# A change to a kernel

A Trainium2 kernel in raw Bass. Each change is traced through the code before it is run; then its result is given, and at the end why.

## The inputs

The reference program's inputs, by name, type and shape:

~~~text
x: float32 [32, 128, 128]
ctx_1024: float32 [32, 77, 128]
mask_BxSxS2_ik0: int32 [32, 128, 77]
mask_1x1xSxS2_ik0: int32 [1, 1, 128, 77]
L0_xattn_Wq: float32 [128, 1024]
L0_xattn_Wk: float32 [128, 1024]
L0_xattn_Wv: float32 [128, 1024]
L0_xattn_Wo: float32 [1024, 128]
L0_ffn_kernel: float32 [128, 128]
L0_ffn_bias: float32 [128]
L0_ffn_a: float32 [128, 16]
L0_ffn_b: float32 [16, 128]
L1_xattn_Wq_w: float32 [128, 128]
L1_xattn_Wq_b: float32 [128]
L1_xattn_Wk_w: float32 [128, 128]
L1_xattn_Wk_b: float32 [128]
L1_xattn_Wv_w: float32 [128, 128]
L1_xattn_Wv_b: float32 [128]
L1_xattn_Wo_w: float32 [128, 128]
L1_xattn_Wo_b: float32 [128]
L1_ffn_w_gate: float32 [512, 128]
L1_ffn_w_up: float32 [512, 128]
L1_ffn_w_down: float32 [128, 512]
~~~

## The kernel

This version passes the check below. Parts that the changes do not touch are left out, as marked.

~~~python
import math
from contextlib import ExitStack
import numpy as np
import concourse.bass as bass
from concourse import mybir
ALU = mybir.AluOpType
ACT = mybir.ActivationFunctionType
F32 = mybir.dt.float32
BF16 = mybir.dt.bfloat16
F32R = mybir.dt.float32r
I32 = mybir.dt.int32
AX = mybir.AxisListType.X
R_ADD = bass.bass_isa.ReduceOp.add
R_MAX = bass.bass_isa.ReduceOp.max
B, S, D, KL = 32, 128, 128, 77
PAIRS = B // 2
# ... lines 17 to 19 left out
FF = 512
EPS = 1e-5
MASKED = -float(2 ** 30)
MAGIC = 1.5 * 2.0 ** 23
# ... lines 24 to 64 left out
class Steps:
    def __init__(self, engine, sem):
        self.engine, self.sem, self.n, self.base = engine, sem, 0, 0
    def did(self, instruction):
        self.n += 1
        return instruction.then_inc(self.sem, 1)
    def wait(self):
        self.engine.wait_ge(self.sem, self.base + self.n)
    def link(self, instruction):
        self.did(instruction)
        self.wait()
    def enter(self, i, first, per):
        self.before, self.per = self.n, per
# ... lines 78 to 82 left out
    sb = lambda name, shape, dt: ctx.enter_context(nc.sbuf_tensor(name, shape, dt))
# ... lines 84 to 103 left out
class FfnWeights:
    def __init__(self, nc, ctx, t):
        sb = lambda name, shape, dt: ctx.enter_context(nc.sbuf_tensor("f0_" + name, shape, dt))
# ... lines 107 to 109 left out
        self.row_max, self.turned, self.lora_sbuf, self.lora_done, self.ready = (
            ctx.enter_context(nc.semaphore("f0_" + n))
            for n in ("row_max", "turned", "lora_sbuf", "lora_done", "w_ready"))
    def row_maxima(self, dve):
        dve.wait_ge(self.t["later_in"], self.t["later_all"])
        self.nc.vector.tensor_reduce(self.w_max[:], self.t["f0"]["w"][:], AX, ALU.max,
                                     apply_absolute_value=True).then_inc(self.row_max, 1)
    def quantise(self, dve, steps, bank):
# ... lines 118 to 121 left out
        steps.wait()
# ... lines 123 to 127 left out
    def add_lora(self, dve, steps, bank):
        w = self.t["f0"]["w"]
        steps.wait()
        dve.wait_ge(self.lora_done, 1)
        self.nc.vector.tensor_tensor(w[:], bank[:, 2 * D:3 * D], w[:], ALU.add).then_inc(self.ready, 1)
    def turn(self, pe, bank):
        tensor, ident = self.nc.tensor, self.t["ident"]
        pe.wait_ge(self.row_max, 1)
        tensor.transpose(bank[:, 0:D], self.w_max[:].broadcast_to([D, D]), ident[:])
        tensor.transpose(bank[0:16, D:2 * D], self.t["f0"]["lora_a"][:], ident[:]).then_inc(self.turned, 1)
# ... lines 138 to 141 left out
class Layer1Start:
    def __init__(self, nc, ctx, t):
        sb = lambda name, shape, dt: ctx.enter_context(nc.sbuf_tensor("s1_" + name, shape, dt))
        sem = lambda name: ctx.enter_context(nc.semaphore("s1_" + name))
# ... lines 146 to 149 left out
        self.st6, self.mv = sb("st6", [S, 2, 6], F32), sb("mv", [S, 2, 2], F32)
        self.var, self.rstd = sb("var", [S, 2], F32), sb("rstd", [S, 2], F32)
        self.xhat = sb("xhat", [S, 2, D], F32)
        self.masks_ready, self.stats_ready, self.rstd_ready, self.xhat_ready, self.bias_added, self.turned = (
            sem(n) for n in ("masks_ready", "stats_ready", "rstd_ready", "xhat_ready", "bias_added", "turned"))
    def masks(self, dve, steps):
        vector, am, kept = self.nc.vector, self.am, self.kept
        dve.wait_ge(self.t["later_in"], self.t["later_all"])
        steps.link(vector.memset(am[:], 0.0))
        steps.did(vector.memset(self.ampad[:], MASKED))
        steps.link(vector.tensor_scalar(am[:, 0:KL], self.t["a1"]["mask"][:], 0.0, MASKED, ALU.is_equal, ALU.mult))
        steps.did(vector.tensor_copy(self.ampad[:, 0:KL], am[:, 0:KL]))
        steps.link(vector.tensor_reduce(kept[:], am[:, 0:KL], AX, ALU.max))
        steps.link(vector.tensor_scalar(kept[:], kept[:], -1.0, float(np.float32(1) / np.sqrt(np.float32(DK1))),
                                        ALU.is_ge, ALU.mult))
        vector.tensor_scalar(self.kept_row[:], self.t["ident"][:], 0.0, kept[:, 0:1], ALU.mult, ALU.add).then_inc(
            self.masks_ready, 1)
    def statistics(self, steps, p):
        vector = self.nc.vector
        for j in range(2):
            steps.did(vector.bn_stats(self.st6[:, j, :], self.t["x"][:, 2 * p + j, :]))
        steps.wait()
        steps.did(vector.memset(self.var[:], EPS))
        for j in range(2):
            steps.did(vector.bn_aggr(self.mv[:, j, :], self.st6[:, j, :]))
        steps.wait()
        vector.tensor_scalar(self.var[:], self.mv[:, :, 1], EPS, None, ALU.add).then_inc(self.stats_ready, 1)
    def deviation(self, pool, p):
        pool.wait_ge(self.stats_ready, p + 1)
        self.nc.gpsimd.tensor_tensor(self.rstd[:], self.var[:], self.t["minus_half"][:, 0:2], ALU.pow).then_inc(
            self.rstd_ready, 1)
    def rows(self, dve, steps, p):
        dve.wait_ge(self.rstd_ready, p + 1)
        dve.wait_ge(self.turned, p)
        for j in range(2):
            last = self.nc.vector.tensor_scalar(self.xhat[:, j, :], self.t["x"][:, 2 * p + j, :], self.mv[:, j, 0:1],
                                                self.rstd[:, j:j + 1], ALU.subtract, ALU.mult)
            if j == 0:
                steps.did(last)
        last.then_inc(self.xhat_ready, 1)
    def bias(self, pool, p, bias, ready):
        pool.wait_ge(*ready)
        pool.wait_ge(self.xhat_ready, p + 1)
        rows = self.t["x"][:, bass.ds(2 * p, 2), :]
        self.nc.gpsimd.tensor_tensor(rows, rows, bias[:].broadcast_to([S, 2, D]), ALU.add).then_inc(self.bias_added, 1)
class LastFfnFront:
    G = 4
    def __init__(self, nc, ctx, t):
        sb = lambda name, shape, dt: ctx.enter_context(nc.sbuf_tensor("f1_" + name, shape, dt))
        sem = lambda name: ctx.enter_context(nc.semaphore("f1_" + name))
        G, NC = self.G, FF // 128
        self.nc, self.t, self.w_in = nc, t, t["f1"]
        self.w_q = [sb(n, [128, NC, 128], BF16) for n in ("wg_q", "wu_q", "wd_q")]
        self.wT = [sb(n, [128, NC, 128], BF16) for n in ("wgT", "wuT", "wdT")]
        self.w_abs, self.w_mean, self.w_inv = (sb(n, [128, 3], F32) for n in ("w_abs", "w_mean", "w_inv"))
        self.down_step = sb("down_step", [128, 1], F32)
        self.plus_magic, self.minus_magic = sb("plus_magic", [128, 1, 1], F32), sb("minus_magic", [128, 1], F32)
        self.st6, self.mv = sb("st6", [S, G, 6], F32), sb("mv", [S, G, 2], F32)
        self.var, self.rstd = sb("var", [S, G], F32), sb("rstd", [S, G, 1], F32)
        self.xhat = sb("xhat", [S, G, D], F32)
# ... lines 210 to 215 stand in the diff
            sem(n) for n in ("stats_ready", "rstd_ready", "scale_ready", "xt_ready", "x_turned", "xqT_ready", "steps_ready"))
    def weight_sum(self, dve, steps, n):
        dve.wait_ge(self.t["later_in"], self.t["later_all"])
        last = self.nc.vector.tensor_reduce(self.w_abs[:, n:n + 1], self.w_in[n][:].rearrange("p c d -> p (c d)"), AX,
                                            ALU.add, apply_absolute_value=True)
        if n < 2:
            steps.did(last)
        else:
            last.then_inc(self.w_sums, 1)
    def magic(self, pool):
        self.nc.gpsimd.memset(self.plus_magic[:], MAGIC).then_inc(self.magic_set, 1)
        self.nc.gpsimd.memset(self.minus_magic[:], -MAGIC).then_inc(self.magic_set, 1)
# ... lines 228 to 233 left out
    def weight_steps(self, dve, steps, bank):
        vector = self.nc.vector
        dve.wait_ge(self.w_means, 1)
        vector.tensor_reduce(self.w_mean[:], bank[:, 0:3 * D].rearrange("p (n d) -> p n d", d=D), AX,
                             ALU.add).then_inc(self.means_read, 1)
        dve.wait_ge(self.means_read, 1)
        steps.link(vector.tensor_scalar(self.w_mean[:], self.w_mean[:], 1.0 / (FF * D), 1e-5, ALU.mult, ALU.max))
        steps.did(vector.tensor_scalar(self.down_step[:], self.w_mean[:, 2:3], 1.0 / 127.0, None, ALU.mult))
        steps.link(vector.reciprocal(self.w_inv[:], self.w_mean[:]))
    def quantise_weight(self, steps, n):
        vector, w = self.nc.vector, self.w_in[n]
        steps.link(vector.tensor_scalar(w[:], w[:], self.w_inv[:, n:n + 1], MAGIC, ALU.mult, ALU.add))
        steps.link(vector.tensor_scalar(w[:], w[:], MAGIC, 1.0, ALU.subtract, ALU.min))
# ... lines 247 to 259 left out
    def gather(self, steps, g, some):
        for j in some:
            steps.did(self.nc.vector.bn_stats(self.st6[:, j, :], self.t["x"][:, self.G * g + j, :]))
    def aggregate(self, steps):
        vector = self.nc.vector
        steps.wait()
        steps.did(vector.memset(self.var[:], EPS))
        for j in range(self.G):
            steps.did(vector.bn_aggr(self.mv[:, j, :], self.st6[:, j, :]))
    def variances(self, steps):
        vector = self.nc.vector
        steps.wait()
        vector.tensor_scalar(self.var[:], self.mv[:, :, 1], EPS, None, ALU.add).then_inc(self.stats_ready, 1)
    def inverse_deviation(self, pool, g):
        pool.wait_ge(self.stats_ready, g + 1)
        self.nc.gpsimd.tensor_tensor(self.rstd[:, :, 0], self.var[:], self.t["minus_half"][:, 0:self.G], ALU.pow).then_inc(
            self.rstd_ready, 1)
    def normalised_rows(self, dve, steps, g):
        dve.wait_ge(self.rstd_ready, g + 1)
        if not isinstance(g, int) or g > 0:
            dve.wait_ge(self.xt_ready, g)
        for j in range(self.G):
            steps.did(self.nc.vector.tensor_scalar(self.xhat[:, j, :], self.t["x"][:, self.G * g + j, :], self.mv[:, j, 0:1],
                                                   self.rstd[:, j, :], ALU.subtract, ALU.mult))
    def row_maxima(self, steps):
        steps.wait()
        steps.did(self.nc.vector.tensor_reduce(self.x_max[:], self.xhat[:], AX, ALU.max, apply_absolute_value=True))
    def row_steps(self, steps, g):
        vector = self.nc.vector
        steps.wait()
        steps.link(vector.tensor_scalar(self.step[:], self.x_max[:], 1e-5, 1.0 / 127.0, ALU.max, ALU.mult))
        vector.reciprocal(self.x_scale[:, :, 0], self.step[:]).then_inc(self.scale_ready, 1)
        steps.did(vector.tensor_copy(self.x_step[:, bass.ds(self.G * g, self.G)], self.step[:]))
    def weighted_steps(self, steps, lo, hi):
        vector, part = self.nc.vector, slice(lo, hi)
        steps.wait()
        vector.tensor_scalar(self.g_step[:, part], self.x_step[:, part], self.w_mean[:, 0:1], None, ALU.mult)
        vector.tensor_scalar(self.u_step[:, part], self.x_step[:, part], self.w_mean[:, 1:2], None,
                             ALU.mult).then_inc(self.steps_ready, 1)
    def round_rows(self, act, g, some):
        act.wait_ge(self.scale_ready, g + 1)
        for j in some:
            last = self.nc.scalar.activation(self.xt[:, j, :], self.xhat[:, j, :], ACT.Identity, bias=self.plus_magic[:, 0, :],
                                             scale=self.x_scale[:, j, :])
        if j == self.G - 1:
            last.then_inc(self.xt_ready, 1)
    def rows(self, pe, g, bank):
        pe.wait_ge(self.xt_ready, g + 1)
# ... lines 308 to 310 left out
    def rows_in(self, act, g, bank):
        act.wait_ge(self.x_turned, g + 1)
        self.nc.scalar.activation(self.xqT[:, bass.ds(self.G * g, self.G), :], bank[:].rearrange("p (j s) -> p j s", s=S),
                                  ACT.Identity, bias=self.minus_magic[:, 0:1]).then_inc(self.xqT_ready, 1)
def layer0_attention(nc, ctx, t):
    sb = lambda name, shape, dt: ctx.enter_context(nc.sbuf_tensor("a0_" + name, shape, dt))
    sem = lambda name: ctx.enter_context(nc.semaphore("a0_" + name))
# ... lines 318 to 325 left out
    xhat = sb("xhat", [S, 2, D], F32)
# ... lines 327 to 346 left out
    mv = sb("mv", [S, 2, 2], F32)
    kept = sb("kept", [S, 2], F32)
    var = sb("var", [S, 2], F32)
    rstd = sb("rstd", [S, 2], F32)
    scale = sb("scale", [S, 2], F32)
# ... lines 352 to 355 left out
    bank = t["bank"]
    pa, ps, po = bank[0:2], bank[2:5], bank[5:8]
    first_weights_in, weights_in, inputs_in = sem("first_weights_in"), sem("weights_in"), [sem(f"inputs_in{i}") for i in range(2)]
    WEIGHTS = 16 * 4
    x_first_in, x_in = sem("x_first_in"), sem("x_in")
    setup = sem("setup")
    stats_ready, rstd_ready, xhat_ready = sem("stats_ready"), sem("rstd_ready"), sem("xhat_ready")
    a_full, a_free = [sem(f"a_full{i}") for i in range(2)], [sem(f"a_free{i}") for i in range(2)]
    s_full, s_free = [sem(f"s_full{i}") for i in range(3)], [sem(f"s_free{i}") for i in range(3)]
    values_full, normalised, turned_full, turned_in, out_full, out_added = (
        sem(n) for n in ("values_full", "normalised", "turned_full", "turned_in", "out_full", "out_added"))
    roped, k_roped, cast_done, half_done = sem("roped"), sem("k_roped"), sem("cast_done"), sem("half_done")
    weights_split, values_split, hi_ready, ctx_ready = (sem(n) for n in ("weights_split", "values_split", "hi_ready", "ctx_ready"))
    dve_step, pool_step = sem("dve_step"), sem("pool_step")
# ... lines 370 to 388 left out
    def pairs_loop(engine, slot, steps=None, per=0):
# ... lines 390 to 415 left out
    def sync(sp, second):
        def load(p, P):
            sp.dma_start(ctx_in[P][:], t["ctx"][bass.ds(2 * p, 2)].rearrange("b k d -> k b d")).then_inc(inputs_in[P], 16)
            sp.dma_start(mask_in[P][:], t["mask0"][bass.ds(2 * p, 2)].rearrange("b s k -> s b k")).then_inc(inputs_in[P], 16)
        load(0, 0)
        for dst, src in ((wq[:], t["Wq0"]), (rope[:], t["c_rope"])):
            sp.dma_start(dst, src).then_inc(first_weights_in, 16)
        for dst, src in ((wk[:], t["Wk0"]), (wv[:], t["Wv0"]), (wo[:], t["Wo0"].rearrange("(t p) n -> p t n", p=128)), (fold_w[:], t["c_fold0"])):
            sp.dma_start(dst, src).then_inc(weights_in, 16)
        load(1, 1)
        for i in range(1, X_CHUNKS):
            sp.dma_start(*x_chunk(i)).then_inc(x_in, 16)
        for dst, src in t["later_loads"]:
            sp.dma_start(dst, src).then_inc(t["later_in"], 16)
# ... lines 430 to 432 left out
        def load_next(p, P):
            if isinstance(p, int) and p + 2 >= PAIRS:
                return
            sp.wait_ge(a_free[0], a_count(p, TURN) + 1)
            load(p + 2, P)
        pairs_loop(sp, slot)
    def gpsimd(pool, second):
        steps = Steps(pool, pool_step)
# ... lines 441 to 445 left out
        def pre(p):
            pool.wait_ge(stats_ready, p + 1)
            nc.gpsimd.tensor_tensor(rstd[:], var[:], t["minus_half"][:, 0:2], ALU.pow).then_inc(rstd_ready, 1)
        def rope_turn(p, P, k):
# ... lines 450 to 453 left out
            nc.gpsimd.tensor_tensor(qr[P][:, 2 * k:2 * k + 2, :, :].rearrange("p t j s -> p (t j) s"), sv, tv,
                                    ALU.add).then_inc(roped, 1)
        def rope_keys(p, P, k):
# ... lines 457 to 461 left out
            nc.gpsimd.tensor_tensor(kr[P][:, lo:hi, :, :].rearrange("p t j s -> p (t j s)"), k_straight[k % 2][:, 0:n * KL],
                                    k_turned[k % 2][:, 0:n * KL], ALU.add).then_inc(k_roped, 1)
# ... lines 464 to 483 left out
    def vector(dve, second):
        steps = Steps(dve, dve_step)
        def masks(p, P):
            dve.wait_ge(inputs_in[P], 32 * (p // 2) + 32 if isinstance(p, int) else (p - P) * 16 + 32)
            steps.link(nc.vector.tensor_scalar(am[P][:, :, 0:KL], mask_in[P][:], 0.0, MASKED, ALU.is_equal, ALU.mult))
            steps.did(nc.vector.tensor_reduce(kept[:], am[P][:, :, 0:KL], AX, ALU.max))
        def statistics(p):
            for j in range(2):
                steps.did(nc.vector.bn_stats(st6[:, j, :], x[:, 2 * p + j, :]))
            steps.wait()
# ... lines 494 to 496 left out
            steps.wait()
            nc.vector.tensor_scalar(var[:], mv[:, :, 1], EPS, None, ALU.add).then_inc(stats_ready, 1)
        def normalised_rows(p):
            steps.wait()
            dve.wait_ge(rstd_ready, p + 1)
            for j in range(2):
                steps.did(nc.vector.tensor_scalar(scale[:, j:j + 1], kept[:, j:j + 1], -1.0, rstd[:, j:j + 1],
                                                  ALU.is_ge, ALU.mult))
            steps.wait()
            for j in range(2):
                last = nc.vector.tensor_scalar(xhat[:, j, :], x[:, 2 * p + j, :], mv[:, j, 0:1], scale[:, j:j + 1],
                                               ALU.subtract, ALU.mult)
                if j == 0:
                    steps.did(last)
            last.then_inc(xhat_ready, 1)
        def split_turned(p, P):
            dve.wait_ge(hi_ready, p + 1)
            nc.vector.tensor_tensor(xT_lo[:], pa[0][:, 0:2 * S], xT_hi[:].bitcast(F32), ALU.subtract).then_inc(a_free[0], 1)
            nc.vector.tensor_tensor(ctxT_lo[P][:], ctxT[:], ctxT_hi[P][:].bitcast(F32), ALU.subtract).then_inc(ctx_ready, 1)
# ... lines 516 to 537 left out
        def rope_last_keys(p, P):
# ... lines 539 to 550 left out
            nc.vector.tensor_tensor(kr[P][:, lo:hi, :, :].rearrange("p t j s -> p (t j s)"), pv,
                                    k_straight[0][:, 0:n * KL], ALU.subtract).then_inc(a_free[bk], 1)
        def maxima(b, P, j):
            for m in range(3):
# ... lines 555 to 561 left out
                nc.vector.tensor_reduce(rows, ps[bk][:, 0:n * KL].rearrange("p (h k) -> p h k", k=KL),
                                        AX, ALU.max).then_inc(s_free[bk], 1)
        def normalise(b):
# ... lines 565 to 567 left out
            nc.vector.tensor_tensor(out_n[:, 0:12, :].rearrange("p (r h) d -> p r h d", r=2), pv[:, :, :, 0:DK0],
                                    rec[:, 0:12, :].rearrange("p (r h) a -> p r h a", r=2).broadcast_to([S, 2, 6, DK0]),
                                    ALU.mult).then_inc(normalised, 1)
# ... lines 571 to 573 left out
            nc.vector.tensor_tensor(out_n[:, 12:16, :], pv[:, :, 0:DK0], rec[:, 12:16, :].broadcast_to([S, 4, DK0]),
                                    ALU.mult).then_inc(normalised, 1)
        def residual(b):
            dve.wait_ge(out_full, b + 1)
            nc.vector.tensor_tensor(x[:, b, :], po[2][:, 0:D], x[:, b, :], ALU.add).then_inc(out_added, 1)
# ... lines 579 to 584 left out
        nc.vector.tensor_tensor(wq_lo[:], wq[:], wq_hi[:].bitcast(F32), ALU.subtract).then_inc(weights_split, 1)
# ... lines 586 to 590 left out
        nc.vector.tensor_tensor(wv_lo[:], wv[:], wv_hi[:].bitcast(F32), ALU.subtract).then_inc(values_split, 1)
# ... lines 592 to 744 left out
    def tensor(pe, second):
        def transposes(p, P):
            pe.wait_ge(xhat_ready, p + 1)
# ... lines 748 to 866 left out
        def slot(b, p, P, j, more):
            first = isinstance(b, int) and b == 0
            if j == 0:
# ... lines 870 to 872 left out
                if last_pair(p):
                    pe.wait_ge(a_free[0], 6 * PAIRS)
# ... lines 875 to 928 left out
def layer1_attention(nc, ctx, t):
    sb = lambda name, shape, dt: ctx.enter_context(nc.sbuf_tensor("a1_" + name, shape, dt))
    sem = lambda name: ctx.enter_context(nc.semaphore("a1_" + name))
    x, bank = t["x"], t["bank"]
# ... lines 933 to 937 left out
    kept_all, xhat = part(spent["wq"], 0, [128, 2, S]), part(spent["wq"], 256, [S, 2, D])
# ... lines 939 to 951 left out
    st6, mv = sb("st6", [S, 2, 6], F32), sb("mv", [S, 2, 2], F32)
    var, rstd = sb("var", [S, 2], F32), sb("rstd", [S, 2], F32)
    w0, bias0, ffn_ready = t["f0"]["w"], t["f0"]["bias"], t["ffn_weights"].ready
# ... lines 955 to 957 left out
    inputs_in = [sem(f"inputs_in{i}") for i in range(2)]
    setup, mask_turned, fold_set = (sem(n) for n in ("setup", "mask_turned", "fold_set"))
    stats_ready, rstd_ready, xhat_ready, bias_added = (sem(n) for n in ("stats_ready", "rstd_ready", "xhat_ready", "bias_added"))
    a_turned, qk_full, values_full = sem("a_turned"), sem("qk_full"), sem("values_full")
    turned_in, ctx_repeated, q_ready, k_ready, vals_in = (
        sem(n) for n in ("turned_in", "ctx_repeated", "q_ready", "k_ready", "vals_in"))
    x_full, s_full, s_free = ([sem(f"{n}{i}") for i in range(3)] for n in ("x_full", "s_full", "s_free"))
    m_full, fold_ready, maxima_ready, half_done = sem("m_full"), sem("fold_ready"), sem("maxima_ready"), sem("half_done")
    vals_ready = sem("vals_ready")
    keys_ready, cast_done = [sem(f"keys_ready{j}") for j in range(2)], [sem(f"cast_done{j}") for j in range(2)]
    o_full, o_free = [sem(f"o_full{i}") for i in range(2)], [sem(f"o_free{i}") for i in range(2)]
    dve_step, pool_step = sem("dve_step"), sem("pool_step")
    t["second_free"] = o_free
    f_xT_ready, f_product, f_done = (sem(n) for n in ("f_xT_ready", "f_product", "f_done"))
# ... lines 972 to 979 left out
    def pairs_loop(engine, slot, steps=None, per=0):
# ... lines 981 to 983 left out
        with engine.Fori(2, PAIRS // 2 - 1) as i:
# ... lines 985 to 989 left out
        if steps:
            steps.leave(PAIRS // 2 - 3)
        for p in (PAIRS - 2, PAIRS - 1):
            for j in range(2):
                slot(2 * p + j, p, p % 2, j, p < PAIRS - 1, p // 2 - 1, p // 2 - 2)
    def more_pre(p):
        return not (isinstance(p, int) and p + 2 >= PAIRS)
    def pair(p, n):
        return isinstance(p, int) and p == n
    def spread(engine, P, j):
        engine.tensor_tensor(
            keys[P][:, j, 0:512].rearrange("p (h k) -> p h k", k=KM),
            k1[:, j:j + 1, 0:KM].broadcast_to([D, 8, KM]),
            BLK.rearrange("p (h a) -> p h a", a=1).broadcast_to([D, 8, KM]), ALU.mult)
        return engine.tensor_tensor(
            keys[P][:, j, 512:640].rearrange("p (h k) -> p h k", k=RPAD)[:, :, 0:KR],
            k1[:, j:j + 1, KM:KL].broadcast_to([D, 8, KR]),
# ... lines 1007 to 1012 stand in the diff
        def load(p, P):
            sp.dma_start(ctx_in[P][:], t["ctx"][bass.ds(2 * p, 2)].rearrange("b k d -> k b d")).then_inc(inputs_in[P], 16)
        def slot(b, p, P, j, more, g, prev):
            if j == 0 and more and not (isinstance(p, int) and p + 2 >= PAIRS):
                sp.wait_ge(turned_in, p + 1)
                load(p + 2, P)
        sp.wait_ge(masks_ready, 1)
        load(0, 0)
        load(1, 1)
        pairs_loop(sp, slot)
        yield
    def gpsimd(pool, third):
        steps = Steps(pool, pool_step)
# ... lines 1026 to 1037 left out
        def deviation(p):
            pool.wait_ge(stats_ready, p + 1)
            nc.gpsimd.tensor_tensor(rstd[:], var[:], t["minus_half"][:, 0:2], ALU.pow).then_inc(rstd_ready, 1)
        def out_bias(p):
            pool.wait_ge(setup, 3)
            pool.wait_ge(xhat_ready, p + 1)
            rows = x[:, bass.ds(2 * p, 2), :]
            nc.gpsimd.tensor_tensor(rows, rows, bo[:].broadcast_to([S, 2, D]), ALU.add).then_inc(bias_added, 1)
# ... lines 1046 to 1049 left out
        def spread_values(p, P):
            pool.wait_ge(vals_in, p + 1)
            for j in range(2):
                steps.did(nc.gpsimd.tensor_tensor(
                    vals[P][:, j, 0, :, 0:DK1].rearrange("p (t e) d -> p t e d", e=2),
                    vtmp[:, j, 0, :].rearrange("p (t e d) -> p t e d", e=2, d=DK1),
                    HALF.rearrange("p (a e b) -> p a e b", a=1, b=1).broadcast_to([128, 8, 2, DK1]), ALU.mult))
                last = nc.gpsimd.tensor_tensor(
                    vals[P][:, j, 1, :, 0:DK1].rearrange("p (r h) d -> p r h d", r=2),
                    vtmp[:, j, 1, :].rearrange("p (r h d) -> p r h d", r=2, d=DK1),
                    EIGHTH.rearrange("p (a h b) -> p a h b", a=1, b=1).broadcast_to([128, 2, 8, DK1]), ALU.mult)
                last.then_inc(vals_ready, 1)
        def ffn_bias(p):
            start.bias(pool, p, bias0, (setup, 3))
# ... lines 1064 to 1072 left out
        def slot(b, p, P, j, more, g, prev):
            if turn(P, j, g, 2):
                front.inverse_deviation(pool, g)
# ... lines 1076 to 1086 left out
        yield
    def vector(dve, third):
        steps = Steps(dve, dve_step)
        def statistics(p):
            dve.wait_ge(fold_set, 1)
            dve.wait_ge(f_done, p + 1)
            for j in range(2):
                steps.did(nc.vector.bn_stats(st6[:, j, :], x[:, 2 * p + j, :]))
            steps.wait()
            steps.did(nc.vector.memset(var[:], EPS))
            for j in range(2):
                steps.did(nc.vector.bn_aggr(mv[:, j, :], st6[:, j, :]))
            steps.wait()
            nc.vector.tensor_scalar(var[:], mv[:, :, 1], EPS, None, ALU.add).then_inc(stats_ready, 1)
        def normalised_rows(p):
            dve.wait_ge(rstd_ready, p + 1)
            dve.wait_ge(turned_in, p)
            for j in range(2):
                last = nc.vector.tensor_scalar(xhat[:, j, :], x[:, 2 * p + j, :], mv[:, j, 0:1], rstd[:, j:j + 1],
                                               ALU.subtract, ALU.mult)
                if j == 0:
                    steps.did(last)
            last.then_inc(xhat_ready, 1)
        def queries(p, P):
            dve.wait_ge(k_ready, p + 1)
            nc.vector.scalar_tensor_tensor(q1[P][:], pa[:, 0:2 * S].rearrange("p (j s) -> p j s", s=S), bq[:, 0:1],
                                           kept_all[:], ALU.add, ALU.mult).then_inc(q_ready, 1)
        def maxima(b):
            for i in (1, 0):
                dve.wait_ge(x_full[i], b + 1)
                steps.did(nc.vector.tensor_reduce(max_m[:, 8 * i:8 * i + 8],
                                                  px[i][:].rearrange("p (h k) -> p h k", k=KM), AX, ALU.max))
            dve.wait_ge(x_full[2], b + 1)
            steps.link(nc.vector.tensor_reduce(max_r[:], pr[:, 0:256].rearrange("p (h k) -> p h k", k=RPAD), AX, ALU.max))
            nc.vector.tensor_tensor(row_max, max_m[:], max_r[:], ALU.max).then_inc(maxima_ready, 1)
        def normalise(b):
            dve.wait_ge(o_full[0], b + 1)
            pv = po[:, 0:H1 * (DK1 + 1)].rearrange("p (h d) -> p h d", d=DK1 + 1)
            steps.link(nc.vector.reciprocal(rec[:], pv[:, :, DK1:]))
            nc.vector.tensor_tensor(out_n[:], pv[:, :, 0:DK1], rec[:].broadcast_to([S, H1, DK1]),
                                    ALU.mult).then_inc(o_free[0], 1)
        def residual(b):
            dve.wait_ge(o_full[1], 2 * b + 2)
            nc.vector.tensor_tensor(x[:, b, :], PROJECTED, x[:, b, :], ALU.add).then_inc(o_free[1], 1)
        def ffn_residual(p):
            dve.wait_ge(f_product, p + 1)
            dve.wait_ge(start.bias_added, p + 1)
            rows = x[:, bass.ds(2 * p, 2), :]
            nc.vector.tensor_tensor(rows, pm[:, 0:2 * D].rearrange("p (j d) -> p j d", d=D), rows, ALU.add).then_inc(f_done, 1)
        dve.wait_ge(mask_turned, 1)
        steps.did(nc.vector.tensor_copy(fold[:], pm[:].bitcast(BF16)[0:FOLD, 0:S]))
        steps.did(nc.vector.tensor_copy(kept_all[:], pm[:, 128:128 + 2 * S].rearrange("p (j s) -> p j s", s=S)))
        nc.vector.tensor_tensor(bo[:, 0, :], pm[:, 384:384 + D], bo[:, 0, :], ALU.add).then_inc(fold_set, 1)
        steps.wait()
        yield
# ... lines 1142 to 1144 left out
        yield
        normalised_rows(0)
        start.rows(dve, steps, 1)
        yield
# ... lines 1149 to 1151 left out
        yield
        maxima(0)
        yield
        normalised_rows(1)
        def slot(b, p, P, j, more, g, prev):
            first = isinstance(b, int) and b == 0
            if not first:
                normalise(b - 1)
            if j == 0 and more_pre(p):
                start.statistics(steps, p + 2)
            if j == 1 and more_pre(p):
                ffn_residual(p + 2)
                statistics(p + 2)
            if turn(P, j, g, 0):
                front.gather(steps, g, (0, 1, 2))
            if turn(P, j, g, 1):
                front.gather(steps, g, (3,))
# ... lines 1169 to 1176 stand in the diff
                start.rows(dve, steps, p + 2)
            if pair(p, 0):
                for n in (0, 1) if j == 0 else (2,):
                    front.weight_sum(dve, steps, n)
            if pair(p, 1) and j == 0:
                front.weight_steps(dve, steps, pm)
            if pair(p, PAIRS - 2):
                front.quantise_weight(steps, j)
            if pair(p, PAIRS - 1) and j == 0:
                front.quantise_weight(steps, 2)
            if pair(p, PAIRS - 1) and j == 1:
                front.weighted_steps(steps, 0, B - 2 * front.G)
            if not first:
                dve.wait_ge(bias_added, p + j)
                residual(b - 1)
            if j == 1 and more_pre(p):
                normalised_rows(p + 2)
            if turn(P, j, g, 1):
# ... lines 1195 to 1200 stand in the diff
        normalise(B - 1)
        next(third)
        residual(B - 1)
    def scalar(act, third):
        def transposed(p, P):
            act.wait_ge(a_turned, p + 1)
            nc.scalar.copy(xT[:], pa[:, 0:2 * S])
            nc.scalar.copy(ctxT[:], pa[:, 2 * S:2 * S + 2 * KL]).then_inc(turned_in, 1)
        def repeat_context(p):
# ... lines 1210 to 1213 left out
        def keys_in(p):
            act.wait_ge(qk_full, p + 1)
            act.wait_ge(keys_ready[1], p)
            nc.scalar.activation(k1[:], pa[:, 2 * S:2 * S + 2 * KL].rearrange("p (j k) -> p j k", k=KL), ACT.Identity,
                                 bias=bk[:, 0:1]).then_inc(k_ready, 1)
# ... lines 1219 to 1247 left out
        yield
# ... lines 1249 to 1254 left out
        yield
        values_in(0)
        cast_keys(0, 0, 1)
        def slot(b, p, P, j, more, g, prev):
            first = isinstance(b, int) and b == 0
# ... lines 1260 to 1271 left out
                    keys_in(p + 1)
                    repeat_context(p + 1)
                    cast_queries(p + 1, 1 - P)
            if turn(P, j, prev, 1):
                front.round_rows(act, prev, (0, 1))
            if j == 1 and more:
                values_in(p + 1)
            if turn(P, j, prev, 1):
# ... lines 1280 to 1292 stand in the diff
        turned_out(B - 1)
    def tensor(pe, third):
        def transposes(p, P):
            pe.wait_ge(xhat_ready, p + 1)
            pe.wait_ge(inputs_in[P], 16 * (p // 2) + 16 if isinstance(p, int) else (p - P) * 8 + 16)
            pe.wait_ge(vals_in, p)
            for j in range(2):
                nc.tensor.transpose(pa[:, j * S:(j + 1) * S], xhat[:, j, :], t["ident"][:])
# ... lines 1301 to 1394 left out
        def ffn_turn(p):
            pe.wait_ge(start.xhat_ready, p + 1)
            pe.wait_ge(f_done, p)
            for j in range(2):
                last = nc.tensor.transpose(pm[:, j * S:(j + 1) * S], start.xhat[:, j, :], t["ident"][:])
# ... lines 1400 to 1406 left out
        pe.wait_ge(first_free[1], 6 * PAIRS)
# ... lines 1408 to 1411 left out
        yield
        pe.wait_ge(fold_set, 1)
        ffn_turn(0)
        yield
        pe.wait_ge(ffn_ready, 1)
        ffn_project(0)
        yield
        pe.wait_ge(first_free[0], 6 * PAIRS)
        transposes(0, 0)
        ffn_turn(1)
        yield
        queries_keys(0)
        ffn_project(1)
        yield
        values_rows(0)
        yield
        pe.wait_ge(setup, 11)
        score_maxima(0, 0, 0, 0, True)
        yield
        turn_maxima(0)
        def slot(b, p, P, j, more, g, prev):
            first = isinstance(b, int) and b == 0
# ... lines 1434 to 1452 left out
                values_rows(p + 1)
            if pair(p, PAIRS - 1) and j == 0:
                pe.wait_ge(front.xqT_ready, PAIRS // 2 - 2)
                front.turn_weight(pe, 0, pm)
                front.turn_weight(pe, 1, pa)
            if pair(p, PAIRS - 1) and j == 1:
                front.turn_weight(pe, 2, pa)
            values(b, p, P, j)
# ... lines 1461 to 1467 stand in the diff
                ffn_project(p + 2)
            if j == 0 or more:
                turn_maxima(b + 1)
        pairs_loop(pe, slot)
        next(third)
        turn_out(B - 1)
        out_projection(B - 1)
    return dict(sync=sync, gpsimd=gpsimd, vector=vector, scalar=scalar, tensor=tensor)
def layer1_ffn(nc, ctx, t):
    sb = lambda name, shape, dt: ctx.enter_context(nc.sbuf_tensor("f1_" + name, shape, dt))
    sem = lambda name: ctx.enter_context(nc.semaphore("f1_" + name))
    x, bank = t["x"], t["bank"]
    G = 4
    TURNS, UNITS = B // G, B // 2
    NC = FF // 128
    front = t["front"]
    wT, g_step, u_step, xqT = front.wT, front.g_step, front.u_step, front.xqT
    down_step, plus_magic, minus_magic = front.down_step, front.plus_magic, front.minus_magic
    LAST = TURNS - 1
    spent = t["spent"]
# ... lines 1488 to 1512 stand in the diff
        def hidden(u, e):
            h = u % 2
            dve.wait_ge(silu_ready, 2 * u + e + 1)
            dve.wait_ge(up_full, 2 * u + e + 1)
            nc.vector.scalar_tensor_tensor(hid[h][:, e, :], pU[e][:], u_step[:, 2 * u + e:2 * u + e + 1],
                                           silu[:, e, :], ALU.mult, ALU.mult).then_inc(h_free, 1)
# ... lines 1519 to 1540 stand in the diff
                residual(u - 1)
            if u == 0:
                front.row_steps(steps, LAST - 1)
                dve.wait_ge(t["second_free"][1], 2 * B)
                front.gather(steps, LAST, range(G))
            if u + 1 < UNITS:
                hidden(u + 1, 0)
            if u == 0:
                front.aggregate(steps)
            if u + 1 < UNITS:
                hidden(u + 1, 1)
# ... lines 1552 to 1568 stand in the diff
                nc.scalar.activation(silu[:, e, :], pG[e][:], ACT.Silu,
                                     scale=g_step[:, 2 * u + e:2 * u + e + 1]).then_inc(silu_ready, 1)
# ... lines 1571 to 1595 stand in the diff
    def tensor(pe):
        def gate_up(u, e):
            if u == 0:
                pe.wait_ge(front.xqT_ready, LAST - 1)
                pe.wait_ge(front.w_ready, 3)
            elif u >= UNITS - 4:
                pe.wait_ge(front.xqT_ready, u // 2 + 1)
            if u > 0:
                pe.wait_ge(h_free, 2 * (u - 1) + e + 1)
            nc.tensor.matmul(pG[e][:], xqT[:, 2 * u + e, :], wT[0][:].rearrange("p c d -> p (c d)"),
                             start=True, stop=True).then_inc(gate_full, 1)
            nc.tensor.matmul(pU[e][:], xqT[:, 2 * u + e, :], wT[1][:].rearrange("p c d -> p (c d)"),
# ... lines 1608 to 1614 stand in the diff
                    last = nc.tensor.transpose(pH[e][:, S * c:S * c + S], ht[:, e, S * c:S * c + S], t["ident"][:])
                last.then_inc(h_turned, 1)
        def down(u):
            for e in range(2):
                pe.wait_ge(hqT_ready, 2 * u + e + 1)
                if u == 0:
                    pe.wait_ge(t["second_free"][1], 2 * B)
                elif e == 0:
                    pe.wait_ge(y_free, 2 * u)
                for c in range(NC):
                    last = nc.tensor.matmul(pY[:, D * e:D * e + D], hqT[:, e, c, :],
                                            wT[2][:, c, :], start=c == 0, stop=c == NC - 1)
                last.then_inc(y_full, 1)
        for e in range(2):
            gate_up(0, e)
        yield
        for u in range(UNITS):
            if u + 1 < UNITS:
                gate_up(u + 1, 0)
            if u > 0:
                down(u - 1)
            if u + 1 < UNITS:
                gate_up(u + 1, 1)
            if u in (2, 6):
                front.rows(pe, LAST - 1 + u // 6, pX)
            turn_hidden(u)
        down(UNITS - 1)
    return dict(sync=sync, gpsimd=gpsimd, vector=vector, scalar=scalar, tensor=tensor)
def build(nc, t):
    with ExitStack() as top:
        sb = lambda name, shape, dt: top.enter_context(nc.sbuf_tensor(name, shape, dt))
# ... lines 1646 to 1651 left out
        single.append(top.enter_context(nc.psum_tensor("bank7", [128, 512], F32)))
        t["bank"] = [*single[0:5], t["bank56"][:, 0:512], t["bank56"][:, 512:1024], single[5]]
        t["ids_in"] = top.enter_context(nc.semaphore("ids_in"))
        t["x_out"] = top.enter_context(nc.semaphore("x_out"))
# ... lines 1656 to 1669 left out
        def _(sp):
            program(sp, "sync")
# ... lines 1672 to 1705 left out
~~~

## The check

Each version is built for the chip and then run in the instruction-level simulator with its race detector on. The run must end, and the outputs must be finite and agree with the reference within bounds. A version can fail by a data race, a semaphore race, a deadlock, NaN or inf, wrong values, a read of memory that it has not written, or a refusal by the build. The simulator fills memory that was never written with NaN and refuses most reads of bytes that still belong to an earlier tile.

## Change 1, to the kernel above

~~~diff
--- before.py
+++ after.py
@@ -210,6 +210,7 @@
         self.x_max, self.step, self.x_scale = sb("x_max", [S, G], F32), sb("step", [S, G], F32), sb("x_scale", [S, G, 1], F32)
         self.x_step, self.g_step, self.u_step = (sb(n, [S, B], F32) for n in ("x_step", "g_step", "u_step"))
         self.xt = sb("xt", [S, G, D], F32)
+        self.first_silu = sb("first_silu", [128, 1], F32)
         self.magic_set, self.w_sums, self.w_means, self.means_read, self.w_quant, self.w_turned, self.w_ready = (
             sem(n) for n in ("magic_set", "w_sums", "w_means", "means_read", "w_quant", "w_turned", "w_ready"))
         self.stats_ready, self.rstd_ready, self.scale_ready, self.xt_ready, self.x_turned, self.xqT_ready, self.steps_ready = (
@@ -1007,6 +1008,9 @@
             BLK.rearrange("p (h a) -> p h a", a=1).broadcast_to([D, 8, KR]), ALU.mult)
     def turn(P, j, g, at):
         return 2 * P + j == at and not (isinstance(g, int) and g < 0)
+    def back(P, j, prev):
+        last = isinstance(prev, int) and prev == PAIRS // 2 - 3
+        return turn(P, j, prev, 1 if last else 3)
     front = t["front"]
     front.xqT = t["spent"]["qb"][:].rearrange("p (b s) -> p b s", s=S)
     def sync(sp, third):
@@ -1169,8 +1173,6 @@
                 front.aggregate(steps)
             if turn(P, j, g, 2):
                 front.normalised_rows(dve, steps, g)
-            if turn(P, j, g, 3):
-                front.row_maxima(steps)
             if turn(P, j, prev, 0):
                 front.row_steps(steps, prev)
             if j == 0 and more_pre(p):
@@ -1195,6 +1197,8 @@
                 front.variances(steps)
             if j == 0 or more:
                 maxima(b + 1)
+            if turn(P, j, g, 3):
+                front.row_maxima(steps)
             if j == 0 and more:
                 queries(p + 1, 1 - P)
         pairs_loop(dve, slot, steps, 56)
@@ -1280,13 +1284,14 @@
                 front.round_rows(act, prev, (2, 3))
             if j == 1 and more:
                 cast_keys(p + 1, 1 - P, 1)
-            if turn(P, j, prev, 1):
+            if back(P, j, prev):
                 front.rows_in(act, prev, pm)
             if pair(p, PAIRS - 1) and j == 0:
                 front.copy_weight(act, 0, pm)
                 front.copy_weight(act, 1, pa)
             if pair(p, PAIRS - 1) and j == 1:
                 front.copy_weight(act, 2, pa)
+                nc.scalar.activation(front.first_silu[:], front.minus_magic[:], ACT.Silu)
         act.wait_ge(front.magic_set, 2)
         pairs_loop(act, slot)
         next(third)
@@ -1461,7 +1466,7 @@
             if pair(p, 0) and j == 1:
                 pe.wait_ge(f_done, 3)
                 front.turn_sums(pe, pm)
-            if turn(P, j, prev, 1):
+            if back(P, j, prev):
                 pe.wait_ge(f_done, p + 3 if more_pre(p) else PAIRS)
                 front.rows(pe, prev, pm)
             if j == 0 and more_pre(p):
@@ -1488,25 +1493,59 @@
     hid = [part(spent[n], 0, [S, 2, FF]) for n in ("out_n", "oTn")]
     silu, ht = part(spent["qr1"], 0, [S, 2, FF]), part(spent["qr1"], 1024, [S, 2, FF])
     hqT = part(spent["kr1"], 0, [128, 2, NC, S], BF16)
-    h_max, h_step = sb("h_max", [S, 2], F32), sb("h_step", [S, 2], F32)
+    h_max, h_step = [sb(f"h_max{i}", [S, 2], F32) for i in range(2)], sb("h_step", [S, 2], F32)
+    xhat_ready = sem("xhat_ready")
     h_scale = [sb(f"h_scale{i}", [S, 2], F32) for i in range(2)]
     d_step = [sb(f"d_step{i}", [S, 2], F32) for i in range(2)]
     dve_step, pool_step = sem("dve_step"), sem("pool_step")
-    gate_full, up_full, silu_ready, h_free, hid_scaled, ht_ready, h_turned, hqT_ready, y_full, y_free = (
-        sem(n) for n in ("gate_full", "up_full", "silu_ready", "h_free", "hid_scaled", "ht_ready", "h_turned",
+    ht_ready, d_ready = [sem(f"ht_ready{e}") for e in range(2)], sem("d_ready")
+    gate_full, up_full, silu_ready, h_free, hid_scaled, h_turned, hqT_ready, y_full, y_free = (
+        sem(n) for n in ("gate_full", "up_full", "silu_ready", "h_free", "hid_scaled", "h_turned",
                          "hqT_ready", "y_full", "y_free"))
     pX, pU, pG, pH, pY = bank[0], (bank[1], bank[4]), bank[2:4], bank[5:7], bank[7]
     def sync(sp):
-        def store(g):
-            sp.wait_ge(y_free, G * g + G)
-            sp.dma_start(t["out"][bass.ds(G * g, G)].rearrange("b s d -> s b d"),
-                         x[:, bass.ds(G * g, G), :]).then_inc(t["x_out"], 16)
-        with sp.Fori(0, TURNS) as g:
-            store(g)
-        sp.wait_ge(t["x_out"], 16 * TURNS)
+        def store(u):
+            sp.wait_ge(y_free, 2 * u + 2)
+            sp.dma_start(t["out"][bass.ds(2 * u, 2)].rearrange("b s d -> s b d"),
+                         x[:, bass.ds(2 * u, 2), :]).then_inc(t["x_out"], 16)
+        with sp.Fori(0, UNITS) as u:
+            store(u)
+        sp.wait_ge(t["x_out"], 16 * UNITS)
         yield
     def gpsimd(pool):
-        front.inverse_deviation(pool, LAST)
+        def round_hidden(u):
+            h = u % 2
+            pool.wait_ge(hid_scaled, u + 1)
+            if u > 0:
+                pool.wait_ge(h_turned, 2 * u)
+            nc.gpsimd.tensor_scalar(ht[:, 1, :], hid[h][:, 1, :], h_scale[h][:, 1:2], MAGIC, ALU.mult,
+                                    ALU.add).then_inc(ht_ready[1], 1)
+        def down_steps(u):
+            h = u % 2
+            nc.gpsimd.tensor_scalar(d_step[h][:], h_max[h][:], 1e-5, down_step[:, 0:1], ALU.max, ALU.mult).then_inc(d_ready, 1)
+        def normalised_rows():
+            pool.wait_ge(front.rstd_ready, LAST + 1)
+            pool.wait_ge(front.xt_ready, LAST)
+            for j in range(G):
+                last = nc.gpsimd.tensor_scalar(front.xhat[:, j, :], x[:, G * LAST + j, :], front.mv[:, j, 0:1],
+                                               front.rstd[:, j, :], ALU.subtract, ALU.mult)
+            last.then_inc(xhat_ready, 1)
+        def round_rows(g):
+            pool.wait_ge(front.scale_ready, g + 1)
+            for j in range(G):
+                last = nc.gpsimd.tensor_scalar(front.xt[:, j, :], front.xhat[:, j, :], front.x_scale[:, j, :], MAGIC,
+                                               ALU.mult, ALU.add)
+            last.then_inc(front.xt_ready, 1)
+        for u in range(UNITS):
+            round_hidden(u)
+            down_steps(u)
+            if u == 0:
+                round_rows(LAST - 1)
+            if u == 1:
+                front.inverse_deviation(pool, LAST)
+                normalised_rows()
+            if u == 3:
+                round_rows(LAST)
         yield
     def vector(dve):
         steps = Steps(dve, dve_step)
@@ -1519,22 +1558,23 @@
         def hidden_steps(u):
             h = u % 2
             dve.wait_ge(h_free, 2 * u + 2)
-            steps.did(nc.vector.tensor_reduce(h_max[:], hid[h][:], AX, ALU.max, apply_absolute_value=True))
-            steps.wait()
-            steps.did(nc.vector.tensor_scalar(d_step[h][:], h_max[:], 1e-5, down_step[:, 0:1], ALU.max, ALU.mult))
-            steps.did(nc.vector.tensor_scalar(h_step[:], h_max[:], 1e-5, 1.0 / 127.0, ALU.max, ALU.mult))
-            steps.wait()
+            if u > 1:
+                dve.wait_ge(d_ready, u - 1)
+            steps.link(nc.vector.tensor_reduce(h_max[h][:], hid[h][:], AX, ALU.max, apply_absolute_value=True))
+            steps.link(nc.vector.tensor_scalar(h_step[:], h_max[h][:], 1e-5, 1.0 / 127.0, ALU.max, ALU.mult))
             nc.vector.reciprocal(h_scale[h][:], h_step[:]).then_inc(hid_scaled, 1)
         def residual(u):
             h = u % 2
-            dve.wait_ge(y_full, 2 * u + 2)
+            dve.wait_ge(d_ready, u + 1)
             for e in range(2):
+                if e == 0 or u == UNITS - 1:
+                    dve.wait_ge(y_full, 2 * u + (1 if u == UNITS - 1 else 2) + e)
                 nc.vector.scalar_tensor_tensor(x[:, 2 * u + e, :], pY[:, D * e:D * e + D], d_step[h][:, e:e + 1],
                                                x[:, 2 * u + e, :], ALU.mult, ALU.add).then_inc(y_free, 1)
         dve.wait_ge(front.steps_ready, 1)
-        for e in range(2):
-            hidden(0, e)
-        yield
+        hidden(0, 0)
+        yield
+        hidden(0, 1)
         for u in range(UNITS):
             hidden_steps(u)
             if u > 0:
@@ -1552,17 +1592,16 @@
             if u == 0:
                 front.variances(steps)
             if u == 2:
-                front.normalised_rows(dve, steps, LAST)
+                dve.wait_ge(xhat_ready, 1)
+                front.row_maxima(steps)
             if u == 3:
-                front.row_maxima(steps)
+                front.row_steps(steps, LAST)
             if u == 4:
-                front.row_steps(steps, LAST)
-            if u == 5:
                 front.weighted_steps(steps, B - 2 * G, B)
         residual(UNITS - 1)
     def scalar(act):
-        def gate(u):
-            for e in range(2):
+        def gate(u, es=(0, 1)):
+            for e in es:
                 if u > 0:
                     act.wait_ge(h_free, 2 * (u - 1) + e + 1)
                 act.wait_ge(gate_full, 2 * u + e + 1)
@@ -1571,25 +1610,23 @@
         def round_hidden(u):
             h = u % 2
             act.wait_ge(hid_scaled, u + 1)
-            for e in range(2):
-                nc.scalar.activation(ht[:, e, :], hid[h][:, e, :], ACT.Identity, bias=plus_magic[:, 0, :],
-                                     scale=h_scale[h][:, e:e + 1]).then_inc(ht_ready, 1)
+            nc.scalar.activation(ht[:, 0, :], hid[h][:, 0, :], ACT.Identity, bias=plus_magic[:, 0, :],
+                                 scale=h_scale[h][:, 0:1]).then_inc(ht_ready[0], 1)
         def hidden_in(u):
             for e in range(2):
                 act.wait_ge(h_turned, 2 * u + e + 1)
                 nc.scalar.activation(hqT[:, e], pH[e][:].rearrange("p (c s) -> p c s", s=S), ACT.Identity,
                                      bias=minus_magic[:, 0:1]).then_inc(hqT_ready, 1)
         act.wait_ge(front.steps_ready, 1)
-        gate(0)
-        yield
+        gate(0, (0,))
+        yield
+        gate(0, (1,))
         for u in range(UNITS):
             if u + 1 == UNITS - 4:
                 act.wait_ge(front.steps_ready, 2)
             if u + 1 < UNITS:
                 gate(u + 1)
             round_hidden(u)
-            if u in (1, 5):
-                front.round_rows(act, LAST - 1 + u // 5, range(G))
             if u in (2, 6):
                 front.rows_in(act, LAST - 1 + u // 6, pX)
             hidden_in(u)
@@ -1608,7 +1645,7 @@
                              start=True, stop=True).then_inc(up_full, 1)
         def turn_hidden(u):
             for e in range(2):
-                pe.wait_ge(ht_ready, 2 * u + e + 1)
+                pe.wait_ge(ht_ready[e], u + 1)
                 if u > 0:
                     pe.wait_ge(hqT_ready, 2 * (u - 1) + e + 1)
                 for c in range(NC):
~~~

### Trace

1. The hunks, in order.
- `first_silu` is a new SBUF [128,1] F32 buffer.
- `back(P, j, prev)` is added: position 3, or 1 when `prev` is the Python int 5.
- `front.row_maxima` moves behind `maxima(b + 1)` in the same slot (`x_max`, `xhat`).
- ACT `rows_in` and PE `rows` (bank `pm`, `xt`, `xqT`) follow `back`; a Silu into `first_silu` is added.
- In the last FFN, `h_max` becomes two buffers; `xhat_ready` and `d_ready` are new semaphores; `ht_ready` is split by `e`.
- Stores go by unit (16 DMAs). GpSimd takes `round_hidden` for e=1, `d_step`, the last group's `xhat` and both `xt` roundings.
- DVE `hidden_steps` and `residual` change their waits; the start is split around `yield`; the late row work moves one unit earlier.
- ACT keeps e=0; PE waits on `ht_ready[e]`.

2. Does the `first_silu` input exist? `minus_magic` is set by `magic`, and ACT runs `act.wait_ge(front.magic_set, 2)` before its loop. Silu at -12582912 tends to -0, which is finite, and no printed line reads the result. Closed.

3. Does moving `row_maxima` break a count? It stays in the same slot, so 56 per iteration holds. `row_steps` runs a slot later and starts with `steps.wait()`; its read of `x_max` is linked before the next `row_maxima`. For g=6 at p=15, j=1 there is no `maxima`, and `row_steps(LAST - 1)` comes in the FFN at u=0. Closed.

4. Does `back` lose a group? The loop is `Fori(2, 7)`; the last pairs 14 and 15 give prev = 7-2 = 5, hence position 1 at p=14, j=1. That precedes p=15, j=0, where PE waits `xqT_ready` 6 (`PAIRS // 2 - 2`). Inside the loop prev is symbolic, so position 3 is used; the count stays six. PE waits `f_done` p+3, which `ffn_residual(p + 2)` makes in the j=1 slot; at p=13 that is 16, the total. No cycle appears there.

5. Can `xt` be overwritten early? ACT `rows_in(prev)` waits `x_turned` before ACT reaches `round_rows(prev + 1)`, so PE has read it. The next `ffn_turn` into `pm` lies in a j=0 slot both before and after the change; its surroundings are left out, so no fault is claimed from it.

6. The stores: `sp.wait_ge(y_free, 2 * u + 2)` for u=0 asks 2, u=7 asks 16, u=15 asks 32. Each residual instruction adds 1, so both rows of the unit are written. The final wait is 16*16 = 256, the sum of all DMAs. Closed.

7. GpSimd `round_hidden`: the inputs are ready at `hid_scaled` u+1. `ht[:, 1]` is free at `h_turned` 2u, meaning both turns of u-1. Can DVE `hidden(u + 2, 1)` overwrite `hid[h]` while Pool reads? It waits `up_full`, from `gate_up(u + 2, 1)`, which PE issues after `turn_hidden(u)`, whose e=1 pass waits `ht_ready[1]` u+1. That chain orders it. ACT's `ht[:, 0]` is protected by `hidden_in(u - 1)`, which waits both turns.

8. `h_max[h]`: `hidden_steps(2)` waits `d_ready` 1 and `hidden_steps(15)` waits 14, so Pool has read unit u-2. `d_step[h]`: Pool writes it for u+2 after `hid_scaled` u+3, which DVE gives after `residual(u)` in its queue; the Trainium skill calls the VectorE queue strict FIFO. The read waits `d_ready` u+1. `down_step` comes from DVE long before. All of these are SBUF operands, so GpSimd touches no PSUM.

9. The last row group. At u=0 Pool rounds group 6 after `scale_ready` 7. The older `xt` was read by PE before `gate_up(0)`, which itself waited `xqT_ready` 6, and DVE passed through `up_full` before `row_steps`. At u=1 Pool waits `stats_ready` 8, `rstd_ready` 8 and `xt_ready` 7, then writes `xhat`. DVE waits `xhat_ready` 1 at u=2, so it cannot read early, nor overwrite `x_scale` before Pool's rounding finished. At u=3 `row_steps(LAST)` gives `scale_ready` 8 and Pool rounds group 7. PE `rows(6)` in u=2 precedes `gate_up(4)`, on which DVE's u=3 `hidden(4, ...)` depends, so `xt` is free.

10. Does Pool form a cycle with DVE? At u=3 Pool waits `scale_ready` 8 after giving `d_ready` 4; DVE's `residual(2)` needs only `d_ready` 3 and `y_full` 6. At u=2 DVE waits `xhat_ready`, which Pool makes after unit 1. `xt_ready` gets ACT increments 1 to 6, then Pool's 7 and 8, the former ordered before through PE. No deadlock or semaphore ambiguity is found.

11. `weighted_steps(24, 32)` at u=4 reads `x_step` written at u=0 and u=3, behind `steps.wait()`. ACT wants `steps_ready` 2 only before unit 12. The split start hands over `hidden(0, 1)` after `yield`; `hidden_steps(0)` still waits `h_free` 2. Closed.

12. `residual` and bank `pY = bank[7]`. For u=0 or u=7, e=0 waits `2 * u + 2`, so PE has finished both halves, and `down(u + 1)` waits `y_free` before writing. For u=15 the wait is `2 * u + 1 + e`: e=0 waits 31, e=1 waits 32. PE raises 31 after its e=0 matmuls, then waits only `hqT_ready` 32 (`elif e == 0` skips `y_free` for e=1) and writes `pY[:, D:2 * D]`.

13. Does anything order DVE's read of `pY[:, 0:D]` against those e=1 matmuls? `hqT_ready` 32 comes from ACT after `h_turned` 32, with no dependence on `residual(15)`. DVE does not wait for PE's second half. The columns are disjoint, but 128 fp32 columns each sit in one 2 KiB bank and all four quadrants. The Trainium skill states that a TensorE write and a VectorE read in one bank and quadrant collide even at disjoint columns. The earlier wait for both halves was what prevented it.

14. Could timing save it? ACT's second `hidden_in` may end after the DVE read, but that is latency, not a dependency. `queries` supports the weight of this: it waits `k_ready` though it does not use `k1`, keeping DVE out of bank `pa` until ACT has read it.

15. Weighing: the Pool hand-offs, stores and moved row work all have closing waits. The unordered sharing of bank 7 in the last unit remains, present on every schedule as missing order even if the overlap itself is only possible. The forecast is a PSUM bank conflict reported as a data race; the doubt is whether the detector works by bank.

Verdict before the run: it fails with a data race (chance of passing: 35 in 100).

### Result

The version failed with a data race.

~~~text
PsumBankConflict: PSUM bank conflict (core 0): PE WRITE(bank7) and the earlier DVE READ(bank7) both use PSUM bank 7, partitions 0-31, and nothing orders them: the earlier instruction is DVE instruction #1540 and engine PE is only synchronized with DVE instructions through #1539.
Prior Instruction I-2584 : DVE TensorScalarPtr wait:S[f1_y_full]>=31 out=[dt.float32@x_all_set+3840:[[4096, 128], [1, 128]]] in=[dt.float32@bank7_set:[[512, 128], [1, 128]], dt.float32@f1_d_step1_set:[[2, 128], [1, 1]], dt.float32@x_all_set+3840:[[4096, 128], [1, 128]]] op0=AluOpType.mult reverse0=False op1=AluOpType.add reverse1=False apply_transpose=False is_tensor_scalar_addr=False is_scalar_tensor_tensor=True is_tensor_tensor_scan=False negate_second_output=False  update:S[f1_y_free]++1
Current Instruction I-7572 :  PE Matmult wait:S[f1_hqT_ready]>=32 out=[dt.float32@bank7_set+128:[[512, 128], [1, 128]]] in=[dt.bfloat16@f1_wdT_set:[[512, 128], [1, 128]], dt.bfloat16@a0_kr1_set+512:[[2464, 128], [1, 128]]] start_tensor_calc=True stop_tensor_calc=False tile_size=(128, 128) tile_position=(0, 0) 
~~~

## Trying a fix

Step 13 found it: DVE I-2584, past `f1_y_full` 31, reads bank 7's first half while PE I-7572, past `f1_hqT_ready` 32, writes its second. The repair needs separate banks; the spent `pX` keeps the early start, which waiting for 32 would remove.

~~~diff
--- before.py
+++ after.py
@@ -1504,4 +1504,6 @@
                          "hqT_ready", "y_full", "y_free"))
     pX, pU, pG, pH, pY = bank[0], (bank[1], bank[4]), bank[2:4], bank[5:7], bank[7]
+    def product(u, e):
+        return (pX if u == UNITS - 1 and e == 1 else pY)[:, D * e:D * e + D]
     def sync(sp):
         def store(u):
@@ -1570,5 +1572,5 @@
                 if e == 0 or u == UNITS - 1:
                     dve.wait_ge(y_full, 2 * u + (1 if u == UNITS - 1 else 2) + e)
-                nc.vector.scalar_tensor_tensor(x[:, 2 * u + e, :], pY[:, D * e:D * e + D], d_step[h][:, e:e + 1],
+                nc.vector.scalar_tensor_tensor(x[:, 2 * u + e, :], product(u, e), d_step[h][:, e:e + 1],
                                                x[:, 2 * u + e, :], ALU.mult, ALU.add).then_inc(y_free, 1)
         dve.wait_ge(front.steps_ready, 1)
@@ -1660,5 +1662,5 @@
                     pe.wait_ge(y_free, 2 * u)
                 for c in range(NC):
-                    last = nc.tensor.matmul(pY[:, D * e:D * e + D], hqT[:, e, c, :],
+                    last = nc.tensor.matmul(product(u, e), hqT[:, e, c, :],
                                             wT[2][:, c, :], start=c == 0, stop=c == NC - 1)
                 last.then_inc(y_full, 1)
~~~

PE's last four matmuls go to bank 0 while DVE reads bank 7; DVE's second read still waits for `y_full` 32. Bank 0 is free: ACT's last `rows_in` from `pX` gives `xqT_ready` 8, and PE waits for 8 in `gate_up(14, e)`, before `down(15)`. No count or allocation changes. The remaining risk is a value fault or another conflict in the closing instructions that the abort hid. Chance of passing: 90 in 100.

The patched version passed the check.

The run confirms that the PSUM conflict is gone and the outputs agree, in the simulator; the patched version was not run on a chip. The patch cures the fault and gives up no overlap. "The repair needs separate banks" is too strong: order would also close it, by restoring DVE's wait for both halves, or by a `y_free` wait of 31 on PE before its e=1 matmuls.

## Why change 1 failed

The rule that decides the case comes from the message and from the Trainium skill's PSUM page: a TensorE write and a VectorE read must be ordered by bank and quadrant, not by column. Before the change, `dve.wait_ge(y_full, 2 * u + 2)` let both halves finish ahead of either read. The fault can show on a chip: an overlap raises `PSUM_COLLISION`, and the colliding read mostly gets wrong data.

The trace in hindsight. The verdict was right. Steps 12 and 13 decided it, with the two waits and the missing order in `pY`.

Step 5's placing of `ffn_turn` in a j=0 slot rests on left-out lines, and step 4's count of six relies partly on the left-out loop body.

The doubt in step 15, whether the detector works by bank, is settled: it reports disjoint columns of one bank. The trace named no second fault, and the run of the patched version showed none. The patched version keeps the Pool hand-offs, the store change and the early start of the last unit's residual.

To carry over. When a wait for a whole PSUM result is split into waits for its parts, check whether the parts share a bank and quadrant, and whether the later part's writer waits for the earlier part's reader.
